# A change to a kernel

A Trainium2 kernel in Tile for eight cores. Each change is traced through the code before it is run; then its result is given, and at the end why.

## The inputs

From the reference program:

~~~python
kernel_name = 'mk_perceiver_d1_seqx_r8_d2a0ea'
~~~

The reference program's inputs, by name, type and shape, before any split over the cores:

~~~text
x: bfloat16 [128, 32, 128]
ctx_768: bfloat16 [128, 257, 96]
L0_xattn_Wq: bfloat16 [128, 1024]
L0_xattn_Wk: bfloat16 [96, 1024]
L0_xattn_Wv: bfloat16 [96, 1024]
L0_xattn_Wo: bfloat16 [1024, 128]
L0_xattn_bo: bfloat16 [128]
L0_attn_mix_k: bfloat16 [1, 1, 128]
L0_attn_mix_v: bfloat16 [1, 1, 128]
L0_attn_mix_r: bfloat16 [1, 1, 128]
L0_attn_W_key: bfloat16 [128, 128]
L0_attn_W_value: bfloat16 [128, 128]
L0_attn_W_receptance: bfloat16 [128, 128]
L0_attn_W_output: bfloat16 [128, 128]
L0_attn_time_decay: bfloat16 [16]
L0_attn_time_first: bfloat16 [16]
L0_ffn_Wr: bfloat16 [8, 128]
L0_ffn_br: bfloat16 [8]
L0_ffn_W1: bfloat16 [8, 512, 128]
L0_ffn_b1: bfloat16 [8, 512]
L0_ffn_W2: bfloat16 [8, 128, 512]
L0_ffn_b2: bfloat16 [8, 128]
~~~

## The kernel

This version passes the check below.

~~~python
from contextlib import nullcontext
from concourse import mybir
from concourse.masks import make_identity
dt = mybir.dt
F = mybir.ActivationFunctionType
A = mybir.AluOpType
AX = mybir.AxisListType
BF, FP = dt.bfloat16, dt.float32
G = 2
NB = 8
RAW = 2
SLOW = False
URG = 13
def input_shard_spec():
    ax = ("core_a", "core_b", "hbm")
    return {"x": (ax, None, None), "ctx_768": (ax, None, None)}
class K:
    pass
def load(nc, ins, cp):
    k = K()
    V, S, T, P, D = nc.vector, nc.scalar, nc.tensor, nc.gpsimd, nc.sync
    def c(shape, d, name):
        return cp.tile(shape, d, name=name)
    k.c = c
    k.x = c([128, G, 2, 128], BF, "x_in")
    k.wkT = c([128, 8, 96], BF, "wkT")
    k.wqT = c([128, 8, 128], BF, "wqT")
    k.wvT = c([128, 8, 96], BF, "wvT")
    k.ctxA = c([128, 16, 2, 128], BF, "ctxA")
    k.ctx = c([128, 16, 2, 96], BF, "ctx")
    k.cl = c([16, 96], BF, "cl")
    k.clw = c([1, RAW, 96], BF, "clw")
    k.clb = c([128, 16, 96], BF, "clb")
    k.wo = c([128, 8, 128], BF, "wo")
    k.bo_b = c([128, 128], BF, "bo_b")
    k.rwn = c([128, 4, 128], BF, "rwn")
    k.sm = c([48, 128], BF, "sm")
    k.td = c([1, 2, 16], BF, "td")
    k.wr = c([8, 129], BF, "wr")
    k.b2 = c([8, 128], BF, "b2")
    k.w1n = c([128, 32, 128], BF, "w1n")
    def ctx_load(eng, lo, hi):
        eng.dma_start(out=k.ctx[:, lo:hi].rearrange("p b j e -> p b (j e)"),
                      in_=ins["ctx_768"][lo:hi, 0:256, :].rearrange("b (p j) e -> p b (j e)", j=2))
    D.dma_start_transpose(k.wkT[:], ins["L0_xattn_Wk"][:, :])
    S.dma_start(out=k.x[:].rearrange("p a i c -> p a (i c)"),
                in_=ins["x"][:, :, :].flatten().rearrange("(a p ic) -> p a ic", a=G, p=128))
    S.dma_start(out=k.cl[:], in_=ins["ctx_768"][:, 256, :])
    D.dma_start_transpose(k.wqT[:], ins["L0_xattn_Wq"][:, :])
    for j in range(2):
        S.dma_start(out=k.ctxA[:, 0:RAW, j, 0:96],
                    in_=ins["ctx_768"][0:RAW, 0:256, :].rearrange("b (p j) e -> p b j e", j=2)[:, :, j])
    S.dma_start(out=k.clw[:], in_=ins["ctx_768"][0:RAW, 256, :].unsqueeze(0))
    D.dma_start(out=k.clb[:, RAW:], in_=ins["ctx_768"][RAW:, 256, :].partition_broadcast(128))
    ctx_load(D, RAW, 4)
    ctx_load(D, 4, 8)
    D.dma_start_transpose(k.wvT[:], ins["L0_xattn_Wv"][:, :])
    D.dma_start(out=k.wo[:], in_=ins["L0_xattn_Wo"][:, :].rearrange("(j p) c -> p j c", p=128))
    ctx_load(D, 8, 16)
    for n, w in enumerate(("W_key", "W_value", "W_receptance", "W_output")):
        D.dma_start(out=k.rwn[:, n, :], in_=ins["L0_attn_" + w][:, :])
    S.preload_act_table_set("natural_log_exp_and_others")
    return k
def load_small(nc, k, ins):
    P = nc.gpsimd
    for n, w in enumerate(("mix_k", "mix_v", "mix_r")):
        P.dma_start(out=k.sm[n:n + 1, :], in_=ins["L0_attn_" + w][0, :, :])
    P.dma_start(out=k.sm[3:35, :], in_=ins["L0_ffn_b1"][:, :].rearrange("e (c f) -> (e c) f", f=128))
    P.dma_start(out=k.td[:, 0, :], in_=ins["L0_attn_time_decay"][:].unsqueeze(0))
    P.dma_start(out=k.td[:, 1, :], in_=ins["L0_attn_time_first"][:].unsqueeze(0))
    P.dma_start(out=k.bo_b[:], in_=ins["L0_xattn_bo"][:].partition_broadcast(128))
def load_w1(nc, k, ins):
    P = nc.gpsimd
    for q in range(4):
        P.dma_start(out=k.w1n[:, 8 * q:8 * q + 8, :],
                    in_=ins["L0_ffn_W1"][2 * q:2 * q + 2, :, :].rearrange("e (c f) d -> f (e c) d", f=128))
    P.dma_start(out=k.wr[:, 0:128], in_=ins["L0_ffn_Wr"][:, :])
    P.dma_start(out=k.wr[:, 128:129], in_=ins["L0_ffn_br"][:].unsqueeze(1))
    P.dma_start(out=k.b2[:], in_=ins["L0_ffn_b2"][:, :])
def setup(nc, k, ps):
    c = k.c
    V, S, T, P, D = nc.vector, nc.scalar, nc.tensor, nc.gpsimd, nc.sync
    wz = c([128, 512], BF, "wz")
    V.memset(wz[:], 0.0)
    warm = ps.tile([128, 512], FP, name="warm", tag="psO", bufs=2)
    for _ in range(16):
        T.matmul(warm[:], lhsT=wz[:, 0:128], rhs=wz[:], start=True, stop=True)
    k.ident = c([128, 128], BF, "ident")
    make_identity(nc, k.ident[:])
    k.identf = c([128, 128], FP, "identf")
    P.tensor_copy(k.identf[:], k.ident[:])
    k.eps = c([128, 1], FP, "eps")
    V.memset(k.eps[:], 1e-5)
    V.memset(k.ctxA[:, :, :, 97:128], 0.0)
    V.memset(k.ctxA[:, :, :, 96:97], 1.0)
    k.ones = c([128, 128], BF, "ones")
    V.memset(k.ones[:], 0.0)
    V.memset(k.ones[0:1, :], 1.0)
    k.ln20 = c([128, 1], FP, "ln20")
    V.memset(k.ln20[:], -13.862943611198906)
    k.onec = c([128, 1], BF, "onec")
    V.memset(k.onec[:], 1.0)
    k.clr = c([128, RAW, 97], BF, "clr")
    V.memset(k.clr[:], 0.0)
    V.memset(k.clr[0:1, :, 96:97], 1.0)
    k.ctxT = c([128, 16, 2, 128], BF, "ctxT")
    k.M = c([128, 16, 128], BF, "M")
    V.memset(k.M[:, :, 96:128], 0.0)
    k.clT = c([128, 16], FP, "clT")
    k.clZ = c([128, 16], BF, "clZ")
    V.memset(k.clT[:], 0.0)
    V.memset(k.clZ[:], 0.0)
    k.os = [c([128, 2, 4, 128], BF, f"os{n}") for n in range(3)]
    for t in k.os:
        V.memset(t[:, :, :, 96:128], 0.0)
    k.VO = c([128, 16, 128], BF, "VO")
    V.memset(k.VO[96:128], 0.0)
    k.VOs = c([128, 128], BF, "VOs")
    V.memset(k.VOs[96:128, :], 0.0)
    k.q = [c([128, 16, 2, 128], BF, f"q{g}") for g in range(G)]
    k.OT = [c([128, NB, 512], BF, f"OT{g}") for g in range(G)]
    k.hs = [c([128, 4, 256], BF, f"hs{n}") for n in range(3)]
    k.xbo = c([128, G, 2, 128], FP, "xbo")
    k.rwT = c([128, 4, 128], BF, "rwT")
    k.woT = k.rwT[:, 3, :]
    k.w1m = c([128, 32, 128], BF, "w1m")
    k.w1T = c([128, 32, 128], BF, "w1T")
    k.w2T = c([128, 4, 1024], BF, "w2T")
    k.xn3 = [c([128, 2, 128], FP, f"xn3_{g}") for g in range(G)]
    k.x2T = [c([128, NB, 33], BF, f"x2T{g}") for g in range(G)]
    k.ekp = [c([128, NB, 33], FP, f"ekp{g}") for g in range(G)]
    k.ebp = [c([128, NB, 33], FP, f"ebp{g}") for g in range(G)]
    for g in range(G):
        for t in (k.x2T[g], k.ekp[g], k.ebp[g]):
            V.memset(t[:, :, 0:1], 0.0)
        V.memset(k.xn3[g][:, :, 0:1], 1.0)
def cl_prep(nc, k, ps):
    pc = ps.tile([96, 16], BF, name="pc", tag="mm", bufs=2)
    nc.tensor.transpose(pc[:], k.cl[:], k.ident[0:16, 0:16])
    nc.vector.tensor_copy(k.clT[0:96, :], pc[:])
    nc.vector.tensor_copy(k.clZ[0:96, RAW:], pc[:, RAW:])
def ctx_raw(nc, k, ps, lo, hi):
    for lo in range(lo, hi, 2):
        pt = ps.tile([128, 2, 2, 128], BF, name="pct", tag="mm", bufs=2)
        for b in range(2):
            for j in range(2):
                nc.tensor.transpose(pt[:, b, j, :], k.ctxA[:, lo + b, j, :], k.ident[:])
        for b in range(2):
            nc.vector.tensor_scalar(k.ctxT[:, lo + b], pt[:, b], k.clT[:, lo + b:lo + b + 1], None, A.subtract)
def ctx_sub(nc, k, lo, hi):
    nc.gpsimd.tensor_tensor(k.ctxA[:, lo:hi, :, 0:96], k.ctx[:, lo:hi],
                            k.clb[:, lo:hi].unsqueeze(2).to_broadcast([128, hi - lo, 2, 96]), A.subtract)
def ctx_tr(nc, k, lo, hi):
    nc.sync.dma_start_transpose(k.ctxT[:, lo:hi].rearrange("e b j p -> e (b j) p"),
                                k.ctxA[:, lo:hi].rearrange("p b j e -> p (b j e)"))
def fold_q(nc, k, ps):
    for t in range(2):
        pm = ps.tile([128, 2, 512], FP, name="pm", tag="S", bufs=2)
        for a in range(2):
            for q in range(4):
                h = 2 * (4 * a + q) + t
                nc.tensor.matmul(pm[:, a, 96 * q:96 * q + 96], lhsT=k.wqT[64 * t:64 * t + 64, h // 2, :],
                                 rhs=k.wkT[64 * t:64 * t + 64, h // 2, :], start=True, stop=True)
        dst = k.M[:, :, 0:96].rearrange("p (a q t) e -> p t a q e", a=2, t=2)[:, t]
        src = pm[:, :, 0:384].rearrange("p a (q e) -> p a q e", e=96)
        for a in range(2):
            if t:
                nc.scalar.activation(dst[:, a], src[:, a], F.Copy, scale=0.125)
            else:
                nc.vector.tensor_scalar(dst[:, a], src[:, a], 0.125, None, A.mult)
def fold_v(nc, k, ps):
    for j in range(4):
        pm = ps.tile([96, 4, 128], FP, name="pvo", tag="mm", bufs=2)
        for q in range(4):
            h = 2 * (4 * (j // 2) + q) + j % 2
            r0 = 64 * (h % 2)
            nc.tensor.matmul(pm[:, q, :], lhsT=k.wvT[r0:r0 + 64, h // 2, :], rhs=k.wo[r0:r0 + 64, h // 2, :],
                             start=True, stop=True)
        dst = k.VO[0:96].rearrange("p (a q t) e -> p a t q e", a=2, t=2)[:, j // 2, j % 2]
        if j == 2:
            nc.vector.tensor_copy(dst, pm[:])
        else:
            nc.scalar.activation(dst, pm[:], F.Copy)
        yield
    pm = ps.tile([96, 128], FP, name="pvs", tag="mm", bufs=2)
    for j in range(8):
        nc.tensor.matmul(pm[:], lhsT=k.wvT[:, j, :], rhs=k.wo[:, j, :], start=(j == 0), stop=(j == 7))
    nc.vector.tensor_copy(k.VOs[0:96, :], pm[:])
    yield
def prep_rwkv(nc, k, ps):
    c = k.c
    V, S, T, P, D = nc.vector, nc.scalar, nc.tensor, nc.gpsimd, nc.sync
    tdr = c([1, 2, 16, 8], BF, "tdr")
    V.tensor_copy(tdr[:], k.td[:].unsqueeze(3).to_broadcast([1, 2, 16, 8]))
    one = c([1, 1], BF, "one")
    V.memset(one[:], 1.0)
    yield
    smT = ps.tile([128, 48], BF, name="smT", tag="mm", bufs=2)
    T.transpose(smT[:, 0:35], k.sm[0:35, :], k.ident[0:35, 0:35])
    ptd = ps.tile([128, 2], FP, name="ptd", tag="psO", bufs=2)
    for n in range(2):
        T.matmul(ptd[:, n:n + 1], lhsT=tdr[:, n, :, :].rearrange("o h e -> o (h e)"), rhs=one[:],
                 start=True, stop=True)
    yield
    k.cols = c([128, 35], FP, "cols")
    V.tensor_copy(k.cols[:], smT[:, 0:35])
    k.om = c([128, 3], FP, "om")
    V.tensor_scalar(k.om[:], k.cols[:, 0:3], -1.0, 1.0, A.mult, A.add)
    k.eu = c([128, 4], FP, "eu")
    S.activation(k.eu[:, 0:2], ptd[:], F.Exp)
    S.activation(k.eu[:, 2:3], k.eu[:, 0:1], F.Exp, scale=-1.0)
    yield
    yield
    k.wc = c([128, 3], FP, "wc")
    V.tensor_scalar(k.wc[:, 0:1], k.eu[:, 2:3], 1e-7, None, A.max)
    V.tensor_tensor(k.wc[:, 1:2], k.wc[:, 0:1], k.eu[:, 1:2], A.mult)
    V.tensor_scalar(k.wc[:, 2:3], k.wc[:, 0:1], 1e-6, None, A.mult)
    dec = c([128, 33], FP, "dec")
    V.tensor_scalar(dec[:], k.tio[:], k.eu[:, 0:1], 87.3, A.mult, A.is_le)
    V.tensor_scalar(dec[:], dec[:], k.wc[:, 0:1], None, A.mult)
    V.memset(dec[:, 0:1], 0.0)
    V.memset(dec[:, 32:33], 0.0)
    k.dec1 = dec
    yield
def pool_pre(nc, k):
    c, P = k.c, nc.gpsimd
    k.tio = c([128, 33], FP, "tio")
    P.iota(k.tio[:], [[1, 33]], base=0, channel_multiplier=0, allow_small_or_imprecise_dtypes=True)
    k.blk = c([128, 128], BF, "blk")
    P.memset(k.blk[:], 1.0)
    bv = k.blk[:].rearrange("p (h e) -> p h e", e=8)
    P.affine_select(out=bv, in_=bv, pattern=[[-8, 16], [0, 8]], compare_op=A.is_ge, fill=0.0, base=0,
                    channel_multiplier=1)
    P.affine_select(out=bv, in_=bv, pattern=[[8, 16], [0, 8]], compare_op=A.is_ge, fill=0.0, base=7,
                    channel_multiplier=-1)
    k.rank = c([128, 8], FP, "rk")
    P.iota(k.rank[:], [[-1, 8]], base=8, channel_multiplier=0, allow_small_or_imprecise_dtypes=True)
def pool_rwkv(nc, k):
    c, P = k.c, nc.gpsimd
    P.tensor_tensor(k.xbo[:].rearrange("p a i c -> p (a i) c"), k.x[:].rearrange("p a i c -> p (a i) c"),
                    k.bo_b[:].unsqueeze(1).to_broadcast([128, 2 * G, 128]), A.add)
    k.wA = c([128, 3, 128], BF, "wA")
    k.wB = c([128, 3, 128], BF, "wB")
    for w, m in ((k.wA, k.cols), (k.wB, k.om)):
        P.tensor_tensor(w[:], k.rwT[:, 0:3, :], m[:, 0:3].unsqueeze(2).to_broadcast([128, 3, 128]), A.mult)
    k.dec = c([128, NB, 33], FP, "dec8")
    P.tensor_copy(k.dec[:], k.dec1[:].unsqueeze(1).to_broadcast([128, NB, 33]))
def pool_w1(nc, k):
    c, P = k.c, nc.gpsimd
    k.wrm = c([8, 128], FP, "wrm")
    for q in range(4):
        sl = slice(8 * q, 8 * q + 8)
        P.tensor_tensor(k.w1m[:, sl, 1:128], k.w1n[:, sl, 1:128],
                        k.w1n[:, sl, 0:1].to_broadcast([128, 8, 127]), A.subtract)
        P.tensor_copy(k.w1m[:, sl, 0], k.cols[:, 3 + 8 * q:11 + 8 * q])
    P.tensor_tensor(k.wrm[:], k.wr[:, 0:128], k.wr[:, 0:1].to_broadcast([8, 128]), A.subtract)
    P.tensor_copy(k.wrm[:, 0:1], k.wr[:, 128:129])
def w1_tr(nc, k, q):
    sl = slice(8 * q, 8 * q + 8)
    nc.sync.dma_start_transpose(k.w1T[:, sl, :], k.w1m[:, sl, :].rearrange("f n d -> f (n d)"))
def w2_tr(nc, k, ins, q):
    nc.sync.dma_start_transpose(k.w2T[:, :, 256 * q:256 * q + 256],
                                ins["L0_ffn_W2"][2 * q:2 * q + 2, :, :].rearrange("e d f -> (e d) f"))
def prep_router(nc, k, ps):
    pw = ps.tile([128, 8], FP, name="pw", tag="mm", bufs=2)
    nc.tensor.transpose(pw[:], k.wrm[:], k.identf[0:8, 0:8])
    k.wrh = k.c([128, 8], BF, "wrh")
    k.wrl = k.c([128, 8], BF, "wrl")
    nc.vector.tensor_copy(k.wrh[:], pw[:])
    nc.vector.tensor_tensor(k.wrl[:], pw[:], k.wrh[:], A.subtract)
def behind(tc, later, earlier):
    tc.add_manual_dep(later.ins, earlier.ins.name, mybir.DependencyInfo(
        mybir.DependencyClass.NoSync, mybir.DependencyReason.DATA), reason="order")
def ln_stats(nc, k, wp, src):
    V, S = nc.vector, nc.scalar
    st = wp.tile([128, 2, 6], FP, name="st")
    mv = wp.tile([128, 2, 2], FP, name="mv")
    for i in range(2):
        V.bn_stats(st[:, i, :], src[:, i, :])
    for i in range(2):
        V.bn_aggr(mv[:, i, :], st[:, i, :])
    rs = wp.tile([128, 2, 2], FP, name="rs")
    S.activation(rs[:, :, 0], mv[:, :, 1], F.Ln, bias=k.eps[:])
    S.activation(rs[:, :, 1], rs[:, :, 0], F.Exp, scale=-0.5)
    return mv, rs
def ln_apply(nc, src, dst, mr, c0=0):
    mv, rs = mr
    for i in range(2):
        nc.vector.tensor_scalar(dst[:, i, c0:], src[:, i, c0:], mv[:, i, 0:1], rs[:, i, 1:2], A.subtract, A.mult)
def qproj(nc, k, g, wp, ps, first):
    V, S, T, P = nc.vector, nc.scalar, nc.tensor, nc.gpsimd
    mr = ln_stats(nc, k, wp, k.x[:, g])
    yield
    yield
    xn = wp.tile([128, 2, 128], BF, name="xn")
    ln_apply(nc, k.x[:, g], xn, mr)
    yield
    pt = ps.tile([128, 2, 128], BF, name="pt", tag="mm", bufs=2)
    for i in range(2):
        T.transpose(pt[:, i, :], xn[:, i, :], k.ident[:])
    yield
    xnT = wp.tile([128, 256], BF, name="xnT")
    V.tensor_copy(xnT[:], pt[:].rearrange("p i n -> p (i n)"))
    yield
    q = k.q[g]
    if first:
        plan = ((0, 4, "S", S), (4, 2, "mm", V), (6, 4, "S", S), (10, 2, "mm", V), (12, 2, "psO", V), (14, 2, "psO", S))
    else:
        plan = [(h, 2, "mm", (S, V)[h // 2 % 2]) for h in range(0, 16, 2)]
    for h, n, tag, eng in plan:
        pq = ps.tile([128, n, 256], FP, name="pq" + tag, tag=tag, bufs=2)
        for u in range(n):
            T.matmul(pq[:, u, :], lhsT=k.M[:, h + u, :], rhs=xnT[:], start=True, stop=True)
        yield
        dst = q[:, h:h + n].rearrange("e h i p -> e h (i p)")
        if eng is S:
            S.activation(dst, pq[:], F.Copy)
        else:
            V.tensor_copy(dst, pq[:])
        yield
class Attn:
    def __init__(self, nc, k, wp, ps, slow):
        self.nc, self.k, self.wp, self.ps, self.slow = nc, k, wp, ps, slow
        self.s, self.p, self.nm = {}, {}, {}
    def S(self, b):
        nc, k, wp, ps = self.nc, self.k, self.wp, self.ps
        V, S, T = nc.vector, nc.scalar, nc.tensor
        q = k.q[b // NB]
        bl = b % NB
        cs = slice(16 * bl, 16 * bl + 16)
        sT = self.s[b] = ps.tile([128, 2, 512], FP, name="sT", tag="S", bufs=2)
        if self.slow:
            nm = wp.tile([128, 4], FP, name="nm")
            nmb = self.nm[b] = wp.tile([128, 4], BF, name="nmb")
            qb = wp.tile([128, 16, 2, 16], BF, name="qb")
            V.tensor_copy(qb[:], q[:, :, :, cs])
            qf = qb[:].rearrange("e h i p -> e (h i p)")
            for t in range(4):
                sn = ps.tile([128, 256], FP, name="sn", tag="mm", bufs=2)
                T.matmul(sn[:], lhsT=qf[:, 128 * t:128 * t + 128],
                         rhs=k.ctxT[:, b].rearrange("e j p -> e (j p)"), start=True, stop=True)
                V.tensor_reduce(nm[:, t:t + 1], sn[:], AX.X, A.max)
            V.tensor_scalar(nmb[:], nm[:], 0.0, -1.0, A.max, A.mult)
        for j in range(2):
            T.matmul(sT[:, j, :], lhsT=k.ctxT[:, b, j, :], rhs=q[:, :, :, cs], start=True, stop=not self.slow)
            if self.slow:
                for t in range(4):
                    T.matmul(sT[:, j, 128 * t:128 * t + 128], lhsT=nmb[:, t:t + 1].to_broadcast([128, 128]),
                             rhs=k.ident[:], start=False, stop=(t == 3))
    def E(self, b):
        pT = self.p[b] = self.wp.tile([128, 2, 512], BF, name="pT")
        self.nc.scalar.activation(pT[:], self.s[b][:], F.Exp)
    def O(self, b):
        nc, k, wp, ps = self.nc, self.k, self.wp, self.ps
        V, S, T = nc.vector, nc.scalar, nc.tensor
        raw, pT = b < RAW, self.p[b]
        o = self.o = ps.tile([128, 4, 97], FP, name="o", tag="psO", bufs=2)
        if self.slow:
            nmb = self.nm[b]
            el = ps.tile([1, 4, 128], FP, name="el", tag="mm", bufs=2)
            for t in range(4):
                T.matmul(el[:, t, :], lhsT=nmb[:, t:t + 1], rhs=k.ident[:], start=True, stop=True)
            er = wp.tile([1, 4, 128], BF, name="er")
            S.activation(er[:], el[:], F.Exp)
            self.last = wp.tile([128, 4], FP, name="last")
            S.activation(self.last[:], nmb[:], F.Exp)
        if raw:
            if self.slow:
                for t in range(4):
                    T.matmul(o[:, t, :], lhsT=er[:, t, :], rhs=k.clr[0:1, b, :], start=(t == 0), stop=False,
                             skip_group_check=True)
            else:
                T.matmul(o[:], lhsT=k.ones[:], rhs=k.clr[:, b, :].unsqueeze(1).to_broadcast([128, 4, 97]),
                         start=True, stop=False, skip_group_check=True)
        elif not self.slow:
            T.matmul(o[:, :, 96], lhsT=k.ones[:], rhs=k.ones[:, 0:4], start=True, stop=False, skip_group_check=True)
        for t in range(4):
            for j in range(2):
                T.matmul(o[:, t, :], lhsT=pT[:, j, 128 * t:128 * t + 128], rhs=k.ctxA[:, b, j, 0:97],
                         start=(self.slow and not raw and t == 0 and j == 0), stop=(j == 1), skip_group_check=True)
    def N1(self, b):
        k, o = self.k, self.o
        V = self.nc.vector
        r = k.r[:, b, :]
        if self.slow and b >= RAW:
            V.tensor_tensor(r, o[:, :, 96], self.last[:], A.add)
            V.reciprocal(r, r)
        else:
            V.reciprocal(r, o[:, :, 96])
    def N2(self, b):
        k, o = self.k, self.o
        self.nc.vector.tensor_tensor(k.os[(b // 2) % 3][:, b % 2, :, 0:96], o[:, :, 0:96],
                                     k.r[:, b, :].unsqueeze(2).to_broadcast([128, 4, 96]), A.mult)
    def late(self, b):
        return b % NB >= NB - (2, 4)[b // NB]
    def Xd(self, b):
        os, bl = self.k.os[(b // 2) % 3], b % NB
        self.nc.sync.dma_start_transpose(
            self.k.OT[b // NB][:, bl - 1:bl + 1, :].rearrange("e b (t n) -> e (b t) n", t=4),
            os[:].rearrange("n b t e -> n (b t e)"))
    def Xp(self, b):
        os, bl = self.k.os[(b // 2) % 3], b % NB
        pz = self.ps.tile([128, 4, 128], BF, name="pz", tag="psO", bufs=2)
        for t in range(4):
            self.nc.tensor.transpose(pz[:, t, :], os[:, bl % 2, t, :], self.k.ident[:])
        dst = self.k.OT[b // NB][:, bl, :]
        self.nc.scalar.activation(dst, pz[:].rearrange("e t n -> e (t n)"), F.Copy)
def rwkv(nc, k, g, wp, ps, at, x1s, x2s):
    V, S, T, P = nc.vector, nc.scalar, nc.tensor, nc.gpsimd
    if g == 0:
        yT = ps.tile([128, 2, 128], FP, name="yT", tag="mm", bufs=2)
    else:
        yT2 = ps.tile([128, 2, 512], FP, name="yT", tag="S", bufs=2)
        yT = yT2[:, 0, 0:256].rearrange("c (i n) -> c i n", i=2)
    OTv = k.OT[g][:].rearrange("e b (h i p) -> e h i b p", h=16, i=2)
    yv = (yT[:] if g == 0 else yT).rearrange("c i (b p) -> c i b p", b=NB)
    cl = k.clZ[:, g * NB:g * NB + NB].unsqueeze(1).unsqueeze(3).to_broadcast([128, 2, NB, 16])
    for lo, hi in ((0, 4), (4, 8)):
        T.matmul(yv[:, :, lo:hi], lhsT=k.VOs[:], rhs=cl[:, :, lo:hi], start=(lo == 0), stop=False,
                 skip_group_check=True)
        for h in range(16):
            T.matmul(yv[:, :, lo:hi], lhsT=k.VO[:, h, :], rhs=OTv[:, h, :, lo:hi], start=False, stop=(h == 15),
                     skip_group_check=True)
            if h == 7:
                yield
        if lo == 0:
            yield
    yield
    yS = wp.tile([128, 2, 128], FP, name="yS")
    S.activation(yS[:], yT[:] if g == 0 else yT, F.Copy)
    yield
    y = ps.tile([128, 2, 128], FP, name="y", tag=("mm", "psO")[g], bufs=2)
    for i in range(2):
        T.transpose(y[:, i, :], yS[:, i, :], k.identf[:])
    yield
    x1 = wp.tile([128, 2, 128], FP, name="x1")
    x1s[g] = x1
    V.tensor_tensor(x1[:], y[:], k.xbo[:, g], A.add)
    mr = ln_stats(nc, k, wp, x1)
    yield
    yield
    xn = wp.tile([128, 2, 128], BF, name="xn2")
    ln_apply(nc, x1, xn, mr)
    yield
    pt = ps.tile([128, 2, 256], BF, name="pt2", tag="mm", bufs=2)
    for i in range(2):
        T.transpose(pt[:, i, 0:128], xn[:, i, :], k.ident[:])
    yield
    x2T, ekp, ebp = k.x2T[g], k.ekp[g], k.ebp[g]
    for i in range(2):
        V.tensor_copy(x2T[:, :, 1:33].rearrange("c b (p i) -> c b p i", i=2)[:, :, :, i],
                      pt[:, i, 0:128].rearrange("c (b p) -> c b p", p=16))
    yield
    cur, prev = x2T[:, :, 1:33], x2T[:, :, 0:32]
    kv = ps.tile([128, 2, 256], FP, name="kv", tag="mm", bufs=2)
    pr = ps.tile([128, 256], FP, name="pr", tag="mm", bufs=2)
    for n, o in ((0, kv[:, 0, :]), (1, kv[:, 1, :]), (2, pr[:])):
        T.matmul(o, lhsT=k.wA[:, n, :], rhs=cur, start=True, stop=False)
        T.matmul(o, lhsT=k.wB[:, n, :], rhs=prev, start=False, stop=True)
    yield
    ek = wp.tile([128, 256], BF, name="ek")
    S.activation(ek[:], kv[:, 0, :], F.Exp)
    rc = wp.tile([128, 256], FP, name="rc")
    S.activation(rc[:], pr[:], F.Exp, scale=-1.0)
    P.tensor_scalar(rc[:], rc[:], 1e18, None, A.min)
    num0 = wp.tile([128, 256], FP, name="num0")
    V.tensor_tensor(ekp[:, :, 1:33], kv[:, 1, :].rearrange("c (b t) -> c b t", b=NB),
                    ek[:].rearrange("c (b t) -> c b t", b=NB), A.mult)
    P.tensor_scalar(num0[:].rearrange("c (b t) -> c b t", b=NB), ekp[:, :, 1:33], k.wc[:, 1:2], None, A.mult)
    yield
    eb = ps.tile([128, 256], FP, name="eb", tag="mm", bufs=2)
    T.matmul(eb[:], lhsT=k.blk[:], rhs=ek[:], start=True, stop=True)
    yield
    za = wp.tile([128, NB, 33], FP, name="za")
    zb = wp.tile([128, NB, 33], FP, name="zb")
    fl = lambda t: t[:].rearrange("c b t -> c (b t)")
    v3 = lambda t: t[:].rearrange("c (b t) -> c b t", b=NB)
    S.activation(ebp[:, :, 1:33], eb[:].rearrange("c (b t) -> c b t", b=NB), F.Copy)
    S.activation(rc[:], rc[:], F.Ln, bias=1.0)
    V.tensor_tensor_scan(fl(za), fl(ekp), fl(k.dec), 0.0, A.add, A.mult)
    V.tensor_tensor_scan(fl(zb), fl(ebp), fl(k.dec), 0.0, A.add, A.mult)
    yield
    yield
    S.activation(rc[:], rc[:], F.Exp, scale=-1.0)
    den = wp.tile([128, 256], FP, name="den")
    num = wp.tile([128, 256], FP, name="num")
    V.scalar_tensor_tensor(v3(den), ebp[:, :, 1:33], k.wc[:, 1:2], zb[:, :, 0:32], A.mult, A.add)
    V.tensor_scalar(den[:], den[:], k.wc[:, 2:3], None, A.max)
    S.activation(den[:], den[:], F.Ln, scale=2.0 ** -20)
    S.activation(den[:], den[:], F.Exp, scale=-1.0, bias=k.ln20[:])
    yield
    P.tensor_tensor(v3(num), v3(num0), za[:, :, 0:32], A.add)
    P.tensor_tensor(num[:], num[:], rc[:], A.mult)
    yield
    yield
    rw = wp.tile([128, 2, 128], BF, name="rw")
    V.tensor_tensor(rw[:], num[:].rearrange("c (q i) -> c i q", i=2), den[:].rearrange("c (q i) -> c i q", i=2),
                    A.mult)
    yield
    po = ps.tile([128, 2, 128], FP, name="po2", tag="mm", bufs=2)
    for i in range(2):
        T.matmul(po[:, i, :], lhsT=rw[:, i, :], rhs=k.woT, start=True, stop=True)
    yield
    x2 = wp.tile([128, 2, 128], FP, name="x2")
    x2s[g] = x2
    V.tensor_tensor(x2[:], po[:], x1[:], A.add)
    yield
class Ffn:
    def __init__(self, nc, k, g, wp, ps, x2, outb, split):
        self.nc, self.k, self.g, self.wp, self.ps, self.x2, self.outb = nc, k, g, wp, ps, x2, outb
        self.split, self.hp, self.hs, self.y = split, {}, {}, {}
    def pre1(self):
        nc, k, g, wp, ps, x2 = self.nc, self.k, self.g, self.wp, self.ps, self.x2
        V, S, T = nc.vector, nc.scalar, nc.tensor
        mr = ln_stats(nc, k, wp, x2)
        yield
        ln_apply(nc, x2, k.xn3[g], mr, c0=1)
        pt = ps.tile([128, 2, 128], FP, name="pt3", tag="mm", bufs=2)
        for i in range(2):
            T.transpose(pt[:, i, :], k.xn3[g][:, i, :], k.identf[:])
        yield
        self.xb = wp.tile([128, 256], BF, name="xb")
        V.tensor_copy(self.xb[:], pt[:].rearrange("p i n -> p (i n)"))
        self.xl = wp.tile([128, 256], BF, name="xl")
        V.tensor_tensor(self.xl[:], pt[:].rearrange("p i n -> p (i n)"), self.xb[:], A.subtract)
        yield
    def pre2(self):
        nc, k, g, wp, ps = self.nc, self.k, self.g, self.wp, self.ps
        V, S, T = nc.vector, nc.scalar, nc.tensor
        pl = ps.tile([128, 2, 8], FP, name="plg", tag="mm", bufs=2)
        for i in range(2):
            ti = slice(128 * i, 128 * i + 128)
            T.matmul(pl[:, i, :], lhsT=self.xb[:, ti], rhs=k.wrh[:], start=True, stop=False)
            T.matmul(pl[:, i, :], lhsT=self.xb[:, ti], rhs=k.wrl[:], start=False, stop=False)
            T.matmul(pl[:, i, :], lhsT=self.xl[:, ti], rhs=k.wrh[:], start=False, stop=True)
        mx = wp.tile([128, 2], FP, name="mx")
        lg = wp.tile([128, 2, 8], FP, name="lg")
        V.tensor_reduce(mx[:], pl[:], AX.X, A.max)
        V.tensor_tensor(lg[:], pl[:], mx[:].unsqueeze(2).to_broadcast([128, 2, 8]), A.is_equal)
        V.tensor_tensor(lg[:], lg[:], k.rank[:].unsqueeze(1).to_broadcast([128, 2, 8]), A.mult)
        mx2 = wp.tile([128, 2], FP, name="mx2")
        V.tensor_reduce(mx2[:], lg[:], AX.X, A.max)
        self.oh = wp.tile([128, 2, 8], FP, name="oh")
        ohb = wp.tile([128, 2, 8], BF, name="ohb")
        V.tensor_tensor(self.oh[:], lg[:], mx2[:].unsqueeze(2).to_broadcast([128, 2, 8]), A.is_equal)
        V.tensor_copy(ohb[:], self.oh[:])
        yield
        poh = ps.tile([8, 256], BF, name="poh", tag="mm", bufs=2)
        for i in range(2):
            T.transpose(poh[:, 128 * i:128 * i + 128], ohb[:, i, :], k.ident[:])
        yield
        ohT = wp.tile([8, 256], BF, name="ohT")
        V.tensor_copy(ohT[:], poh[:])
        yield
        pb = ps.tile([128, 2, 128], FP, name="pb", tag="mm", bufs=2)
        for i in range(2):
            T.matmul(pb[:, i, :], lhsT=ohT[:, 128 * i:128 * i + 128], rhs=k.b2[:], start=True, stop=True)
        yield
        V.tensor_tensor(self.acc[:], pb[:], self.acc[:], A.add)
        yield
    def W1(self, e):
        k, ps = self.k, self.ps
        if self.split:
            self.hp[e] = [ps.tile([128, 2, 256], FP, name="hp" + t, tag=t, bufs=2) for t in ("S", "mm")]
            out = [self.hp[e][q // 2][:, q % 2, :] for q in range(4)]
        else:
            self.hp[e] = ps.tile([128, 4, 256], FP, name="hp", tag="S", bufs=2)
            out = [self.hp[e][:, q, :] for q in range(4)]
        for q in range(4):
            self.nc.tensor.matmul(out[q], lhsT=k.w1T[:, 4 * e + q, :], rhs=self.xb[:], start=True, stop=True)
    def R(self, e):
        hs = self.hs[e] = self.k.hs[e % 3]
        S, V = self.nc.scalar, self.nc.vector
        if self.split:
            S.activation(hs[:, 0:2], self.hp[e][0][:], F.Relu)
            if e not in (0, 7):
                S.activation(hs[:, 2:4], self.hp[e][1][:], F.Relu)
            else:
                V.tensor_scalar(hs[:, 2:4], self.hp[e][1][:], 0.0, None, A.max)
        else:
            S.activation(hs[:], self.hp[e][:], F.Relu)
    def W2(self, e):
        k, hs = self.k, self.hs[e]
        y = self.y[e] = self.ps.tile([128, 2, 128], FP, name="yf", tag="psO", bufs=2)
        for i in range(2):
            for q in range(4):
                self.lw = self.nc.tensor.matmul(y[:, i, :], lhsT=hs[:, q, 128 * i:128 * i + 128],
                                      rhs=k.w2T[:, q, 128 * e:128 * e + 128], start=(q == 0), stop=(q == 3))
    def Y(self, e):
        y = self.y[e]
        if e == 0:
            self.acc = self.wp.tile([128, 2, 128], FP, name="acc")
        acc = self.acc
        for i in range(2):
            self.nc.vector.scalar_tensor_tensor(self.outb.o(self.g, i) if e == 7 else acc[:, i, :], y[:, i, :],
                                                self.oh[:, i, e:e + 1], (acc if e else self.x2)[:, i, :],
                                                A.mult, A.add)
def adv(gens, n=1):
    while n and gens:
        try:
            next(gens[0])
            n -= 1
        except StopIteration:
            gens.pop(0)
def both(a, b):
    live = [a, b]
    while live:
        for g in list(live):
            try:
                next(g)
                yield
            except StopIteration:
                live.remove(g)
def drain(gens):
    while gens:
        adv(gens)
def mark(nc, k, wp, flag):
    V = nc.vector
    ok = wp.tile([128, 64], BF, name="ok")
    V.tensor_scalar(ok[:], k.r[:].rearrange("p b t -> p (b t)"), 1e-25, None, A.is_ge)
    V.tensor_reduce(flag, ok[:], AX.X, A.min)
def unsafe(nc, k, wp, ps, flags, bad):
    V, T = nc.vector, nc.tensor
    ok = wp.tile([128, 8], BF, name="okc")
    V.tensor_copy(ok[:], flags)
    yield
    pf = ps.tile([1, 8], FP, name="pf", tag="mm", bufs=2)
    T.matmul(pf[:], lhsT=k.onec[:], rhs=ok[:], start=True, stop=True)
    yield
    mn = wp.tile([1, 1], FP, name="mn")
    V.tensor_reduce(mn[:], pf[:], AX.X, A.min)
    V.tensor_scalar(bad[:], mn[:], 127.5, None, A.is_lt)
    yield
class Ends:
    def __init__(self, tc, cp, out):
        self.tc, self.nc = tc, tc.nc
        self.of = out[:, :, :].flatten().rearrange("(r a p ic) -> a p r ic", r=8, a=G, p=128)
        self.mine = [cp.tile([128, 258], BF, name=f"mine{g}") for g in range(G)]
        self.every = [cp.tile([128, 8, 258], BF, name=f"every{g}") for g in range(G)]
    def o(self, g, i):
        return self.mine[g][:, 128 * i:128 * i + 128]
    def send(self, g):
        src, dst = self.mine[g], self.every[g]
        with self.tc.collective(replica_groups=[list(range(8))], shared_outs=[dst[:]], sems=1) as cc:
            cc.remote_dma_broadcast_einops(dst[:], src[:], remote_sem=cc.sems[0], repeat="R p f -> S p R f")
            cc.wait_inc(cc.sems[0], 16, acquire=[dst[:]])
        self.nc.sync.dma_start(out=self.of[g], in_=dst[:, :, 0:256])
def again(nc, k, wp, ps, outb):
    at = Attn(nc, k, wp, ps, True)
    for b in range(16):
        at.S(b)
        at.E(b)
        at.O(b)
        at.N1(b)
        at.N2(b)
        at.Xp(b)
    x1, x2 = [None] * G, [None] * G
    for g in range(G):
        drain([rwkv(nc, k, g, wp, ps, at, x1, x2)])
        f = Ffn(nc, k, g, wp, ps, x2[g], outb, False)
        drain([f.pre1()])
        p2 = f.pre2()
        next(p2)
        for e in range(8):
            f.W1(e)
            f.R(e)
            f.W2(e)
            f.Y(e)
            if e == 3:
                drain([p2])
def body(tc, nc, k, ins, wp, ps, outb, slow, man):
    V, S, T, P, D = nc.vector, nc.scalar, nc.tensor, nc.gpsimd, nc.sync
    at = Attn(nc, k, wp, ps, slow)
    x1, x2 = [None] * G, [None] * G
    setup(nc, k, ps)
    load_small(nc, k, ins)
    pool_pre(nc, k)
    q0 = qproj(nc, k, 0, wp, ps, True)
    adv([q0], 5)
    fold_q(nc, k, ps)
    V.tensor_copy(k.clr[0:1, :, 0:96], k.clw[:])
    cl_prep(nc, k, ps)
    ctx_raw(nc, k, ps, 0, RAW)
    drain([q0])
    for lo, hi in ((2, 4), (4, 8), (8, 12)):
        ctx_sub(nc, k, lo, hi)
    load_w1(nc, k, ins)
    ctx_sub(nc, k, 12, 16)
    tr = D.dma_start_transpose
    sp = {0: [lambda: ctx_tr(nc, k, 8, 12)],
          1: [lambda: tr(k.rwT[:], k.rwn[:].rearrange("o n c -> o (n c)")), lambda: ctx_tr(nc, k, 12, 16)],
          2: [lambda: w2_tr(nc, k, ins, 0)], 4: [lambda: w2_tr(nc, k, ins, 1)],
          6: [lambda: w2_tr(nc, k, ins, 2)], 7: [lambda: w2_tr(nc, k, ins, 3)],
          8: [lambda: w1_tr(nc, k, 0)], 10: [lambda: w1_tr(nc, k, 1)],
          12: [lambda: w1_tr(nc, k, 2)], 13: [lambda: w1_tr(nc, k, 3)]}
    ctx_tr(nc, k, 2, 4)
    ctx_tr(nc, k, 4, 8)
    fv = fold_v(nc, k, ps)
    adv([fv], 2)
    at.S(0)
    at.E(0)
    at.S(1)
    drain([fv])
    drain([prep_rwkv(nc, k, ps)])
    man.__exit__(None, None, None)
    man = tc.manual_schedule(engines={mybir.EngineType.SP, mybir.EngineType.Pool})
    man.__enter__()
    fill = [qproj(nc, k, 1, wp, ps, False)]
    r0, r1 = rwkv(nc, k, 0, wp, ps, at, x1, x2), rwkv(nc, k, 1, wp, ps, at, x1, x2)
    for b in range(16):
        if b == 4:
            pool_rwkv(nc, k)
            pool_w1(nc, k)
        if b == 8:
            drain(fill)
            fill.append(r0)
        with tc.high_priority() if b >= URG else nullcontext():
            if b + 1 < 16:
                at.E(b + 1)
            at.O(b)
        if b == 6:
            drain(fill)
        with tc.high_priority() if b >= URG else nullcontext():
            if b + 2 < 16:
                at.S(b + 2)
            if b > 0 and at.late(b - 1):
                at.Xp(b - 1)
        adv(fill, 1)
        with tc.high_priority() if b >= URG else nullcontext():
            at.N1(b)
        adv(fill, 1)
        with tc.high_priority() if b >= URG else nullcontext():
            at.N2(b)
        if not at.late(b) and b % 2:
            at.Xd(b)
        for f in sp.get(b, []):
            f()
        adv(fill, 3 if b < 6 else 2)
    prep_router(nc, k, ps)
    with tc.high_priority():
        at.Xp(15)
    drain(fill)
    man.__exit__(None, None, None)
    fill = [r1]
    adv(fill, 10)
    f = Ffn(nc, k, 0, wp, ps, x2[0], outb, False)
    drain([f.pre1()])
    p2 = f.pre2()
    for e in range(8):
        if e == 5:
            for g in range(G):
                nc.gpsimd.memset(outb.mine[g][:, 256:258], 1.0)
            mark(nc, k, wp, outb.mine[0][:, 256:257])
        adv(fill, 4)
        f.W1(e)
        f.R(e)
        f.W2(e)
        if e == 0:
            next(p2)
        f.Y(e)
        if e == 3:
            drain([p2])
        if e == 4:
            drain(fill)
            f1 = Ffn(nc, k, 1, wp, ps, x2[1], outb, True)
            fill = [f1.pre1()]
    drain(fill)
    outb.send(0)
    f = f1
    p2 = f.pre2()
    bad = wp.tile([1, 1], dt.int32, name="bad")
    chk = [unsafe(nc, k, wp, ps, outb.every[0][:, :, 256], bad)]
    with tc.manual_schedule():
        f.W1(0)
        f.R(0)
        f.W1(1)
        next(p2)
        for e in range(8):
            f.W2(e)
            if e < 7:
                f.R(e + 1)
            f.Y(e)
            if e < 6:
                f.W1(e + 2)
            adv([p2], 1)
            if e > 2:
                adv(chk, 1)
    outb.send(1)
    with tc.If(nc.values_load(bad[0:1, 0:1], min_val=0, max_val=1) != 0):
        again(nc, k, wp, ps, outb)
        outb.send(0)
        outb.send(1)
def kernel(tc, ins, outs):
    nc = tc.nc
    out = outs[0]
    with tc.sbuf_pool(name="cst", bufs=1) as cp, tc.sbuf_pool(name="wrk", bufs=2) as wp, \
            tc.psum_pool(name="ps", bufs=1) as ps:
        outb = Ends(tc, cp, out)
        man = tc.manual_schedule()
        man.__enter__()
        k = load(nc, ins, cp)
        k.tc = tc
        k.r = cp.tile([128, 16, 4], FP, name="r_all")
        body(tc, nc, k, ins, wp, ps, outb, SLOW, man)
~~~

## The check

Each version is built for the chip and then run in the instruction-level simulator with its race detector on. The run must end, and the outputs must be finite and agree with the reference within bounds. A version can fail by a data race, a semaphore race, a deadlock, NaN or inf, wrong values, a read of memory that it has not written, or a refusal by the build. The simulator fills memory that was never written with NaN and refuses most reads of bytes that still belong to an earlier tile. Tile gives a tile its slot at its first write; tiles of one tag take their slots in the order in which the code first writes them, while other ready work may be reordered; a deadlock over slots is found when the kernel is built.

## Change 1, to the kernel above

~~~diff
--- before.py
+++ after.py
@@ -56,9 +56,7 @@
     ctx_load(D, 4, 8)
     D.dma_start_transpose(k.wvT[:], ins["L0_xattn_Wv"][:, :])
     D.dma_start(out=k.wo[:], in_=ins["L0_xattn_Wo"][:, :].rearrange("(j p) c -> p j c", p=128))
-    ctx_load(D, 8, 16)
-    for n, w in enumerate(("W_key", "W_value", "W_receptance", "W_output")):
-        D.dma_start(out=k.rwn[:, n, :], in_=ins["L0_attn_" + w][:, :])
+    k.ctx_load = ctx_load
     S.preload_act_table_set("natural_log_exp_and_others")
     return k
 def load_small(nc, k, ins):
@@ -694,18 +692,25 @@
           8: [lambda: w1_tr(nc, k, 0)], 10: [lambda: w1_tr(nc, k, 1)],
           12: [lambda: w1_tr(nc, k, 2)], 13: [lambda: w1_tr(nc, k, 3)]}
     ctx_tr(nc, k, 2, 4)
+    k.ctx_load(D, 8, 16)
     ctx_tr(nc, k, 4, 8)
+    for n, w in enumerate(("W_key", "W_value", "W_receptance", "W_output")):
+        D.dma_start(out=k.rwn[:, n, :], in_=ins["L0_attn_" + w][:, :])
     fv = fold_v(nc, k, ps)
     adv([fv], 2)
     at.S(0)
     at.E(0)
     at.S(1)
+    adv([fv], 2)
+    at.E(1)
+    at.O(0)
+    at.N1(0)
+    at.N2(0)
     drain([fv])
-    drain([prep_rwkv(nc, k, ps)])
     man.__exit__(None, None, None)
     man = tc.manual_schedule(engines={mybir.EngineType.SP, mybir.EngineType.Pool})
     man.__enter__()
-    fill = [qproj(nc, k, 1, wp, ps, False)]
+    fill = [prep_rwkv(nc, k, ps), qproj(nc, k, 1, wp, ps, False)]
     r0, r1 = rwkv(nc, k, 0, wp, ps, at, x1, x2), rwkv(nc, k, 1, wp, ps, at, x1, x2)
     for b in range(16):
         if b == 4:
@@ -715,9 +720,10 @@
             drain(fill)
             fill.append(r0)
         with tc.high_priority() if b >= URG else nullcontext():
-            if b + 1 < 16:
+            if 0 < b < 15:
                 at.E(b + 1)
-            at.O(b)
+            if b:
+                at.O(b)
         if b == 6:
             drain(fill)
         with tc.high_priority() if b >= URG else nullcontext():
@@ -727,10 +733,12 @@
                 at.Xp(b - 1)
         adv(fill, 1)
         with tc.high_priority() if b >= URG else nullcontext():
-            at.N1(b)
+            if b:
+                at.N1(b)
         adv(fill, 1)
         with tc.high_priority() if b >= URG else nullcontext():
-            at.N2(b)
+            if b:
+                at.N2(b)
         if not at.late(b) and b % 2:
             at.Xd(b)
         for f in sp.get(b, []):
~~~

### Trace

1. The hunks, in order.
 - `load`: removes `ctx_load(D, 8, 16)`, the write of `k.ctx[:, 8:16]`, and the four `k.rwn` loads. Stores the closure as `k.ctx_load`.
 - `body`, before the loop: `k.ctx_load(D, 8, 16)` goes between `ctx_tr(2, 4)` and `ctx_tr(4, 8)`, and the `rwn` loads after them. `E(1)`, `O(0)`, `N1(0)`, `N2(0)` go between pieces of `fold_v` (tags "mm", "psO"; buffers `pT`, `k.r`, `k.os[0]`).
 - `prep_rwkv` moves from a drain to the head of `fill` (tags "mm", "psO"; `k.cols`, `k.om`, `k.eu`, `k.wc`, `k.dec1`).
 - Loop: `E` is guarded by `0 < b < 15`; `O`, `N1`, `N2` by `b`.

2. Name check. `ctx_load` is a closure over `k` and `ins`, both live, so `k.ctx_load(D, 8, 16)` resolves. Its operands keep their shapes: out is `[128, 8, 192]` and in is `b (p j) e -> p b (j e)` for 8 batches.

3. Who writes `k.ctx[:, 8:16]` before its first read? The tile `k.ctx` is `[128, 16, 2, 96]`. In `load` there remain `ctx_load(D, RAW, 4)`, i.e. batches 2..3, and `ctx_load(D, 4, 8)`, batches 4..7. No memset in `setup` touches `k.ctx`; the memsets there cover `k.ctxA[:, :, :, 96:128]`, a different tile.

4. The readers of `k.ctx` are in `ctx_sub`: `nc.gpsimd.tensor_tensor(k.ctxA[:, lo:hi, :, 0:96], k.ctx[:, lo:hi], ...)`. In `body`, directly after `drain([q0])`, stands `for lo, hi in ((2, 4), (4, 8), (8, 12)): ctx_sub(nc, k, lo, hi)`, then `load_w1`, then `ctx_sub(nc, k, 12, 16)`. The diff leaves these lines where they are; they precede `tr = D.dma_start_transpose` and the `sp` dictionary.
 - Trip (2, 4): reads batches 2..3, written in `load`.
 - Trip (4, 8): reads batches 4..7, written in `load`.
 - Trip (8, 12): reads batches 8..11. Nothing earlier in the code writes them.
 - `ctx_sub(12, 16)`: reads batches 12..15, equally unwritten.
 `k.ctx_load(D, 8, 16)` comes only after all four, after `ctx_tr(nc, k, 2, 4)`.

5. Could Tile still put the load ahead of the subtract? Dependencies are taken from the order in which the code traces accesses. A read followed by a write of the same bytes makes a write-after-read edge: the load waits for the subtract, not the other way round. The first `man` keeps each engine's own program order at this point, but orders nothing between SP and Pool; it is the edge that holds the load back. So the Pool subtract runs on bytes that no instruction has filled, on every schedule. The edge forms no cycle: `ctx_sub(12, 16)` on Pool waits for nothing that sits behind the load on SP. It is therefore no hang. It is also no race, because the pair is ordered, only in the wrong direction.

6. What do those bytes hold? The pool `cst` has bufs=1 and `k.ctx` has its own name, so its slot is not shared with an earlier tile. The bytes are never-written memory, filled with NaN by the simulator. If the read went through, `ctxA[:, 8:16, :, 0:96]` would be NaN minus `clb`; `ctx_tr(8, 12)` at b == 0 and `ctx_tr(12, 16)` at b == 1 would carry that into `ctxT`, and `S(8)` to `S(15)` into the scores. The first wrong event is the subtract's read.

7. Does the `rwn` move have the same flaw? Its reader is `tr(k.rwT[:], k.rwn[:]...)` in `sp[1]`, executed at b == 1, after the new loads. `pool_rwkv` reads `rwT` at b == 4. The order is load, transpose, read, so this move is sound.

8. Does `prep_rwkv` in `fill` finish before its values are used? It has five yields. At b == 0, `adv(fill, 1)` twice and `adv(fill, 3)` make five steps, the fifth of which emits `k.dec1`. `k.cols`, `k.om` and `k.dec1` are first used at b == 4. `k.tio` comes from `pool_pre`, earlier. Timely.

9. Does `qproj` for g = 1 still finish? It has 5 + 16 = 21 yields. Trips 1 to 4 give 20 steps and trip 5 the rest; `drain(fill)` at b == 6 stands before `S(8)`, the first user of `q[1]`. Unaffected.

10. Slots of "psO" around the move: `o(0)`, then `ptd` in b == 0, then `o(1)`, with two buffers. `o(0)` is last read by `N2(0)` before the loop; `ptd` is read by the `eu` Exp on the third step of b == 0, before `o(1)` is traced. For "mm", `smT` is read by the `cols` copy on that same third step. No cycle appears.

11. The peeled first trip: `E(1)` follows `S(1)`, `O(0)` uses `pT` from `E(0)`, and `N1(0)`, `N2(0)` read `self.o` before `O(1)` rebinds it. `S(2)` at b == 0 reuses the slot of `sT(0)`, already read by `E(0)`. In the loop, b = 1 runs `E(2)`, b = 14 runs `E(15)` and b = 15 none; `O` runs for 1..15. Each batch is served exactly once.

12. Weighing. The peeled trip, the `rwn` loads and the `prep_rwkv` move hold up. The context load for batches 8..15 does not: it was moved below its only readers. That fault is certain on every schedule and is met at `ctx_sub(8, 12)`. The forecast is a failure by reading memory never written, with NaN spreading from there as the secondary symptom.

Verdict before the run: it reads memory that it has not written, or goes out of bounds (chance of passing: 3 in 100).

### Result

The version read memory that it had not written, or went out of bounds.

~~~text
concourse.bass_interp.WorkerFailure: Worker process crashed during simulation: 1 (exit code 1), 2 (exit code 1), 3 (exit code 1), 4 (exit code 1), 5 (exit code 1), 6 (exit code 1), 7 (exit code 1), 8 (exit code 1)
Worker 1 raised RuntimeError: Attempt to read data for sbuf tensor ctx_114 (id: 15) accessed memory that's uninitialized
(The other workers' errors are in this exception's `raised`, and on stderr.)
~~~

## Trying a fix

Step 4 found this fault: `ctx_114` in the message is `k.ctx`, and its unwritten batches 8..15 are read from `ctx_sub(8, 12)` on. The repair must trace the load before that subtract, yet keep it behind `ctx_tr(2, 4)` on SP, so both lines move into the loop.

~~~diff
--- before.py
+++ after.py
@@ -682,4 +682,7 @@
     drain([q0])
     for lo, hi in ((2, 4), (4, 8), (8, 12)):
+        if lo == 8:
+            ctx_tr(nc, k, 2, 4)
+            k.ctx_load(D, 8, 16)
         ctx_sub(nc, k, lo, hi)
     load_w1(nc, k, ins)
@@ -692,6 +695,4 @@
           8: [lambda: w1_tr(nc, k, 0)], 10: [lambda: w1_tr(nc, k, 1)],
           12: [lambda: w1_tr(nc, k, 2)], 13: [lambda: w1_tr(nc, k, 3)]}
-    ctx_tr(nc, k, 2, 4)
-    k.ctx_load(D, 8, 16)
     ctx_tr(nc, k, 4, 8)
     for n, w in enumerate(("W_key", "W_value", "W_receptance", "W_output")):
~~~

Both late subtracts now wait for a load traced before them. SP keeps the change's order (transpose 2..3, load 8..15, transpose 4..7, `rwn`), and Pool keeps its own. The SP transpose waits only for the Pool subtract of 2..3, already issued, so no cycle forms. The remaining risk is a fault in the simulator from the peeled trip or from `prep_rwkv` in `fill`, hidden until now; steps 8 to 11 count against it. Chance of passing: 88 in 100.

The patched version passed the check.

The run confirms that `ctx_sub` no longer meets unwritten bytes and that no such fault from those moves was hidden; it was not run on a chip. The patch cures the fault and gives up nothing of the change. The forecast's "waits only for the Pool subtract of 2..3" is false: `ctx_tr(2, 4)` also reads columns 96..127, written by Vector memsets in `setup`. The load could also be traced before the loop, giving up its place behind that transpose.

## Why change 1 failed

The rule comes from the code's order: Tile derives dependencies from traced accesses, so a write traced after a read waits for that read and cannot feed it. In the passing kernel the subtracts were protected by the load of batches 8 to 15 standing in `load`.

A chip would be harmed: by the code, batches 8 to 15 would be formed from whatever SBUF held (not run).

The trace in hindsight. The forecast was right. Step 4 decided it, by walking the `ctx_sub` calls against the loads left in `load`; step 5 rightly closed the hope that Tile would hoist the load.

The result settles that the read is met and stops the run. The NaN spread of step 6 was not run. The patched version keeps the peeled trip, the `rwn` move and the `prep_rwkv` move and passes, which agrees with steps 7 to 11 for the simulator only.

To carry over. When a change moves a load later in a Tile kernel, list every reader that needs the data it brings, slice by slice, and check that each is still traced after it; a load traced after its reader waits for that reader instead of feeding it.
